# A change to a kernel

A Trainium2 kernel in raw Bass. Each change is traced through the code before it is run; then its result is given, and at the end why.

## The inputs

From the reference program:

~~~python
kernel_name = 'mk_vit_tower_d1_tok_img256_r4_ccaee5'
~~~

The reference program's inputs, by name, type and shape:

~~~text
x: float32 [4, 64, 56, 56]
L0_tok_w1: float32 [192, 64]
L0_tok_b1: float32 [192]
L0_tok_w2: float32 [64, 64]
L0_tok_b2: float32 [64]
L0_tok_pos_emb: float32 [7, 7]
L0_attn_Wq: float32 [64, 64]
L0_attn_Wk: float32 [64, 64]
L0_attn_Wv: float32 [64, 64]
L0_ffn_Wr: float32 [64, 8]
L0_ffn_br: float32 [8]
L0_ffn_W1: float32 [8, 64, 128]
L0_ffn_b1: float32 [8, 128]
L0_ffn_W2: float32 [8, 128, 64]
L0_ffn_b2: float32 [8, 64]
L0_ffn_gamma: float32 [64]
L0_ffn_beta: float32 [64]
~~~

## The kernel

This version passes the check below. Parts that the changes do not touch are left out, as marked.

~~~python
import math
import numpy as np
import concourse.bass as bass
from concourse import mybir
from contextlib import ExitStack
F32 = mybir.dt.float32
F16 = mybir.dt.float16
BF16 = mybir.dt.bfloat16
I32 = mybir.dt.int32
LOW = F16
ALU = mybir.AluOpType
ACT = mybir.ActivationFunctionType
AX = mybir.AxisListType
B, C, HT = 4, 64, 56
WS, NH = 4, 8
WT = WS * WS
NTOK = HT * HT
NW = HT // WS
NPAIR = NW * NW // 2
TILES = -(-NTOK // 128)
UT = 5
UPB = TILES // UT
UNITS = B * UPB
# ... lines 24 to 27 left out
HFL = (NTOK - (UPB - 1) * UTOK) // 2
# ... lines 29 to 73 left out
def vit_tower(nc, x, wts, Wq, Wk, Wv, Wr, br, experts, gamma, beta, cst, out, tok):
    ctx = ExitStack()
    with ctx:
# ... lines 77 to 81 left out
        bank = [two[:, 512 * (i - 3):512 * (i - 3) + 512] if i in (3, 4) else ctx.enter_context(nc.psum_tensor(f"bank{i}", [128, 512], F32)) for i in range(8)]
# ... lines 83 to 105 left out
        def cut(n, dt=F32):
# ... lines 107 to 126 left out
        ln_q = sb("ln_q", [128, UT * C])
# ... lines 128 to 143 left out
        yo = [cut(UT * C).rearrange("p (t c) -> p t c", c=C) for _ in range(2)]
        y2 = [cut(UT * C) for _ in range(2)]
        w2f = ln_q[:, 0:C]
# ... lines 147 to 153 left out
        ln_s3 = [ln_s, cut(6 * UT)]
        ln_c3 = [ln_c[:, :], cut(UT * C)]
# ... lines 156 to 165 left out
        gar, ber = (sb(n, [128, C]) for n in ("gar", "ber"))
        ones = sb("ones", [128, 128])
        S = {n: sem(n) for n in (
# ... lines 169 to 207 left out
            "root_ready",
            "tokens_normed",
            "tokens_transposed",
            "tokens_t_copied",
            "window_phase_done",
            "last_values_moved",
            "glob_weights_centred",
            "glob_products_ready",
            "product_max_ready",
            "product_part_ready",
            "job_computed",
            "job_used",
            "query_high",
            "maxima_ready",
            "energies_ready",
            "exp_ready",
            "step_added",
            "sums_copied",
            "expert_input_ready",
            "expert_input_transposed",
            "expert_input_t_copied",
            "router_step_vector",
            "router_step_tensor",
            "logits_shifted",
            "router_exp_ready",
            "gelu_loaded",
            "second_weights_ready",
            "hidden_sums_ready",
            "hidden_ready",
            "expert_sums_ready",
            "expert_sums_copied",
            "expert_out_ready",
            "expert_out_read",
# ... lines 241 to 246 stand in the diff
        )}
        block = ctx.enter_context(nc.Block())
        class Chain:
            def __init__(self, eng, name):
                self.eng, self.sem, self.n = eng, S[name], 0
            def __call__(self, ins, lag=0, meanwhile=None):
                self.n += 1
                ins.then_inc(self.sem, 1)
                if meanwhile:
                    meanwhile()
                if self.n > lag:
                    self.eng.wait_ge(self.sem, self.n - lag)
            def mark(self, ins):
                self.n += 1
                ins.then_inc(self.sem, 1)
                return self.n
            def done(self, n):
                self.eng.wait_ge(self.sem, n)
        def halves(ap):
            return ap.rearrange("p (n q) -> p n q", q=WT)
        def bc(ap, shape):
            return ap.to_broadcast(shape)
        def tk(ap, c=C):
            return ap.rearrange("p (t c) -> p t c", c=c)
        def half(i):
            return HFL if i % UPB == UPB - 1 else HF
        def unit_tiles(u):
            return slice(u * UT, u * UT + UT)
        PAIRS = UT * NKC
        LEAD = 5
        UNIT_ORDER = ("XXEEEEEVVFMMMVVEVEEVXEEVM"
                      "MMVVVEEEEEVVMMEQEVVMMMVVE"
                      "VMEVEEEVTEEVMMMEVVVXXVV")
# ... lines 280 to 372 left out
                        act, end = start + 410, start + 530
                        exp_end[i, n] = end + HANDOVER_NS
                    elif kind == "M":
                        dve, end = start + 603, start + 685
                    elif kind == "L":
                        dve, end = start + 943, start + 484
                    elif kind == "Q":
                        act = max(act, done + 100) + 360
                        start = max(dve, act + 140)
                        dve, end = start + 400, start + 480
                    elif kind == "T":
                        dve, end = start + 412, start + 483
                        shifted[i] = end + HANDOVER_NS
                    else:
                        dve, end = start + (500, 1110)[part], start + (500, 580)[part]
                    free[k] = end + HANDOVER_NS
            return choice
        bank_of = bank_order()
        job_of, njobs = {}, 0
        for kind, i, n in global_work:
            for part in range(0 if kind == "E" else WRITES[kind]):
                job_of[kind, i, n, part] = njobs
                njobs += 1
        STAGES = 8
        def unit_of(it, stage):
            u = it - stage
            return u if 0 <= u < UNITS else None
        def bands_needed(u):
            b, s_ = u // UPB, u % UPB
            return NW * b + min(NW, -(-UP * (s_ + 1) // (NW // 2)))
        def band_rows(u):
            s_ = u % UPB
            return list(range(8 * UT * s_ // NW, min(NW, 8 * UT * (s_ + 1) // NW)))
# ... lines 406 to 411 stand in the diff
        def _(sp):
            def load_x(b):
                head = HEAD_ROWS if b == 0 else 0
                image = []
                for hf in range(2):
                    off = 4 * (1 - hf)
                    image.append(raw[b % 2][64 * hf:64 * hf + 64, off:off + HT * RW].rearrange("p (r c) -> p r c", c=RW))
                    if head:
                        sp.dma_start(image[hf][:, 0:head, 0:HT], x[b, :, 2:2 + head, :]).then_inc(S["image_head_loaded"], 16)
                for hf, im in enumerate(image):
                    sp.dma_start(im[:, head:HT - 2, 0:HT], x[b, :, 2 + head:HT, :]).then_inc(S[f"image_loaded{b % 2}"], 16)
                    sp.dma_start(im[:, HT - 2:HT, 0:HT], x[b, :, 0:2, :]).then_inc(S[f"image_loaded{b % 2}"], 16)
            sp.dma_start(wt[:, :], wts).then_inc(S["win_weights_loaded"], 16)
            load_x(0)
            load_x(1)
            for d, s in ((wq2, Wq), (wk2, Wk), (wv2, Wv)):
                for hf in range(2):
                    sp.dma_start(d[:, 64 * hf:64 * hf + 64], s).then_inc(S["glob_weights_loaded"], 16)
            sp.dma_start(wr[:, :], Wr).then_inc(S["glob_weights_loaded"], 16)
            sp.dma_start(brr[:, :], br.to_broadcast([B, NE])).then_inc(S["glob_weights_loaded"], 16)
            sp.dma_start(gar[:, :], gamma.to_broadcast([128, C])).then_inc(S["glob_weights_loaded"], 16)
            sp.dma_start(ber[:, :], beta.to_broadcast([128, C])).then_inc(S["glob_weights_loaded"], 16)
            for b in range(2, B):
                sp.wait_ge(S["band_ordered"], NW * (b - 1))
                load_x(b)
            for b in range(B):
                sp.wait_ge(S["tokens_normed"], (b + 1) * UPB)
                sp.wait_ge(S["last_values_moved"], 16 * b + 1)
                sp.dma_start(xvd[64:128, b, :], xv[0:64, (b + 1) * TILES - 1, :]).then_inc(S["last_values_moved"], 16)
            sp.wait_ge(S["window_phase_done"], 1)
            sp.wait_ge(S["expert_chosen"], 2)
            for b in range(B):
                for k in range(2):
# ... lines 445 to 461 stand in the diff
        @block.gpsimd
        def _(g):
            ch = Chain(g, "gpsimd_chain")
            for b in range(B):
                ch(g.memset(xw[:, b * UPB * UC + NPAIR * WT:(b + 1) * UPB * UC], 0.0))
            ch(g.memset(ones[:, :], 1.0))
            g.memset(xvd[:, :, :], 0.0).then_inc(S["last_values_moved"], 1)
            ch(g.memset(nhalf[:, :], -0.5))
            ch(g.memset(valid[:, :], 1.0))
            ch(g.memset(valid[64:128, UT - 1:UT], 0.0))
            ch(g.memset(xv[:, :, 63:64], 1.0))
            ch(g.memset(xv.rearrange("p (b t) c -> p b t c", b=B)[64:128, :, TILES - 1, 63:64], 0.0))
            g.wait_ge(S["consts_loaded"], 16)
            g.tensor_copy(id16[:, :], ident).then_inc(S["setup_done"], 1)
            g.wait_ge(S["setup_done"], 1)
            def wrap(b, r0=0, r1=HT):
                if r1 < HT:
                    g.wait_ge(S["image_head_loaded"], 32)
                else:
                    g.wait_ge(S[f"image_loaded{b % 2}"], 64 * (b // 2 + 1))
                rows = raw[b % 2][64:128, 0:HT * RW].rearrange("p (r c) -> p r c", c=RW)
                ch(g.tensor_copy(rows[:, r0:r1, HT:HT + 2], rows[:, r0:r1, 0:2]))
            def order(b, wi):
                band = raw[b % 2][:, 6 + wi * WS * RW:6 + (wi + 1) * WS * RW].rearrange("p (i c) -> p i c", c=RW)
                src = band[:, :, 0:56].rearrange("p i (m q) -> p m i q", q=8)[:, :, :, 0:4]
                at0 = b * UPB * UC + wi * (NW // 2) * WT
                dst = xw[:, at0:at0 + (NW // 2) * WT].rearrange("p (m i q) -> p m i q", i=WS, q=WS)
                g.tensor_copy(dst, src).then_inc(S["band_ordered"], 1)
                g.wait_ge(S["band_ordered"], NW * b + wi + 1)
            def s_shift(u):
                g.wait_ge(S["scores_max_ready"], 2 * u + 2)
                s = s1.rearrange("p (n k) -> p n k", k=WT)
                g.tensor_tensor(s, s, bc(mx.rearrange("p (n o) -> p n o", o=1), [128, UT * NH, WT]), ALU.subtract).then_inc(S["scores_shifted"], 1)
                g.wait_ge(S["scores_shifted"], u + 1)
            def scale_tokens(u):
                y = ln_s[:, 4 * UT:5 * UT]
                g.wait_ge(S["root_ready"], u + 1)
                if u % UPB == UPB - 1:
                    ch(g.tensor_tensor(y, y, valid[:, :], ALU.mult))
                xvu = xv[:, unit_tiles(u), 0:63]
                g.tensor_tensor(xvu, tk(ln_c[:, :])[:, :, 0:63], bc(y.rearrange("p (t o) -> p t o", o=1), [128, UT, 63]), ALU.mult).then_inc(S["tokens_scaled"], 1)
                if u >= 1:
                    g.wait_ge(S["tokens_transposed"], u)
                if u % UPB == UPB - 1:
                    ch(g.tensor_copy(xnu[:, :, 63:128:64], bc(valid[:, :].rearrange("p (t o) -> p t o", o=1), [128, UT, 2])))
                elif u % UPB == 0 and u:
# ... lines 508 to 513 left out
            def root(n, stats):
                var, y = (stats[:, k * UT:(k + 1) * UT] for k in (3, 4))
                g.wait_ge(S["variance_ready"], n + 1)
                g.tensor_tensor(y, var, nhalf[:, :], ALU.pow).then_inc(S["root_ready"], 1)
            wrap(0, 0, HEAD_ROWS)
            for wi in range(NW):
# ... lines 520 to 522 left out
                if wi == 5:
                    g.wait_ge(S["win_weights_loaded"], NW1)
                    g.tensor_tensor(bias[:, :, :], cs[:, C_EDGE:C_EDGE + TILES * WT].rearrange("p (t k) -> p t k", k=WT),
                                    bc(posq.rearrange("p (o k) -> p o k", o=1), [128, TILES, WT]), ALU.add).then_inc(S["setup_done"], 1)
                    g.wait_ge(S["setup_done"], 2)
            for it in range(UNITS + STAGES):
                u = unit_of(it, 1)
                if u is not None:
                    b, s_ = u // UPB + 1, u % UPB
                    if b < B:
                        if s_ == 0:
                            wrap(b)
                        for wi in range(3 * s_, min(NW, 3 * s_ + 3)):
                            order(b, wi)
                u = unit_of(it, 2)
                if u is not None:
                    s_shift(u)
                u = unit_of(it, 5)
                if u is not None:
                    root(u, ln_s[:, :])
                    scale_tokens(u)
            def add_beta(i):
                g.wait_ge(S["expert_input_ready"], i + 1)
                hu = h[:, unit_tiles(i), :]
                ch(g.tensor_tensor(hu, hu, bc(ber[:, :].rearrange("p (o c) -> p o c", o=1), [128, UT, C]), ALU.add))
            g.wait_ge(S["glob_weights_loaded"], NW2)
            for i in range(UNITS - 2):
                root(UNITS + i, ln_s[:, :])
                add_beta(i)
            root(2 * UNITS - 2, ln_s[:, :])
            add_beta(UNITS - 2)
            root(2 * UNITS - 1, ln_s[:, :])
            add_beta(UNITS - 1)
            def out_rest(u):
                g.wait_ge(S["out_normed"], u + 1)
                y3 = tk(y2[u % 2])
                ch(g.tensor_tensor(y3, y3, bc(gar[:, :].rearrange("p (o c) -> p o c", o=1), [128, UT, C]), ALU.mult))
                if u >= 2:
# ... lines 561 to 570 stand in the diff
            a.dma_start(cs[:, :], cst).then_inc(S["consts_loaded"], 16)
            a.wait_ge(S["win_weights_loaded"], NW1)
            a.wait_ge(S["consts_loaded"], 16)
            ch(a.activation(bqs[:, :], bqc, ACT.Copy, scale=float(1 / math.sqrt(C / NH))))
            def out_t_copy(u):
                a.wait_ge(S["win_out_transposed"], u + 1)
                if u >= 1:
                    a.wait_ge(S["projection_ready"], u)
                a.activation(ots, bank[7][:, 0:384], ACT.Copy).then_inc(S["win_out_t_copied"], 1)
            def place_queries(u):
                a.wait_ge(S["queries_projected"], u + 1)
                if u >= 2:
                    a.wait_ge(S["win_scores_ready"], u - 1)
                for hf in range(2):
                    r = slice(64 * hf, 64 * hf + 64)
                    a.activation(qb[u % 2][r, :, 16 * hf:16 * hf + 16], halves(bank[0][r, 0:UC]), ACT.Identity,
                                 bias=bqs[r, :], scale=float(1 / math.sqrt(C / NH))).then_inc(S["queries_placed"], 1)
            def probs_t_copy(u):
                a.wait_ge(S["probs_transposed"], u + 1)
                if u >= 1:
                    a.wait_ge(S["win_out_ready"], u)
                a.activation(pts.rearrange("p n (w k) -> p n w k", k=WT)[:, :, 0::2, :],
                             two[:, 0:UTOK].rearrange("p (n w k) -> p n w k", w=2, k=WT), ACT.Copy).then_inc(S["probs_t_copied"], 1)
            def bias_keys(u):
                a.wait_ge(S["keys_projected"], u + 1)
                if u >= 1:
                    a.wait_ge(S["key_head_masked"], 8 * u)
                a.activation(kk, bank[1][:, 0:UC], ACT.Identity, bias=bkc).then_inc(S["keys_biased"], 1)
            def win_exp(u):
                a.wait_ge(S["scores_shifted"], u + 1)
                if u >= 1:
                    a.wait_ge(S["probs_transposed"], u)
                a.activation(pn, s1, ACT.Exp).then_inc(S["win_exp_ready"], 1)
            def tokens_t_copy(u):
# ... lines 605 to 665 left out
                    exponentials(i, n)
            unnorm(UNITS - 1)
            for j, (src, dst, n) in enumerate(((3, 4, NE), (3, 4, NE), (17, 18, 2))):
                a.wait_ge(S["logits_shifted"], j + 1)
                a.activation(rt[0:B, 8 * dst:8 * dst + n], rt[0:B, 8 * src:8 * src + n], ACT.Exp).then_inc(S["router_exp_ready"], 1)
            a.activation(gelu1, nhalf[:, 0:1], ACT.Gelu).then_inc(S["gelu_loaded"], 1)
            def input_t_copy(u):
                a.wait_ge(S["expert_input_transposed"], u + 1)
                if u >= 2:
                    a.wait_ge(S["hidden_sums_ready"], 4 * (u - 1))
                a.activation(xt3[u % 2], bank[0][:, 0:HF], ACT.Copy).then_inc(S["expert_input_t_copied"], 1)
            def hidden(u):
                if u >= 2:
                    a.wait_ge(S["expert_sums_ready"], u - 1)
                for k in range(2):
                    for side in range(2):
                        n = 2 * k + side
                        a.wait_ge(S["hidden_sums_ready"], 4 * u + n + 1)
                        bk_ = 2 * (u // UPB) + k
                        a.activation(hs[u % 2][k][:, HF * side:HF * side + HF], bank[2 + n][:, 0:HF], ACT.Gelu, bias=chosen[:, bk_, X_B1:X_B1 + 1])\
                            .then_inc(S["hidden_ready"], 1)
            def sums_copy(u):
                a.wait_ge(S["expert_sums_ready"], u + 1)
                a.wait_ge(S["second_weights_ready"], 3 * (u // UPB) + 3)
                if u >= 2:
                    a.wait_ge(S["expert_out_ready"], u - 1)
                a.activation(ys[u % 2], bank[1][:, 0:HF], ACT.Identity, bias=b2t[:, 2 * (u // UPB) + 1:2 * (u // UPB) + 2]).then_inc(S["expert_sums_copied"], 1)
            input_t_copy(0)
            input_t_copy(1)
            for u in range(UNITS):
                hidden(u)
                if u >= 1:
                    sums_copy(u - 1)
# ... lines 699 to 707 stand in the diff
        def _(t):
            t.wait_ge(S["win_weights_loaded"], NW1)
            t.wait_ge(S["consts_loaded"], 16)
            t.wait_ge(S["setup_done"], 1)
            t.wait_ge(S["buffers_zeroed"], 1)
            t.wait_ge(S["value_bias_ready"], 1)
            t.matmul(bank[7][:, 0:C], an[0:C, :], w2b[0:C, 0:C], start=True, stop=True).then_inc(S["value_bias_projected"], 1)
            def keys(u):
                t.wait_ge(S["band_ordered"], bands_needed(u))
                if u >= 1:
                    t.wait_ge(S["keys_biased"], u)
                t.matmul(bank[1][:, 0:UC], wkb, xw[:, u * UC:(u + 1) * UC], start=True, stop=True).then_inc(S["keys_projected"], 1)
            def queries(u):
                if u >= 3:
                    t.wait_ge(S["win_out_picked"], u - 2)
                t.matmul(bank[0][:, 0:UC], wqb, xw[:, u * UC:(u + 1) * UC], start=True, stop=True).then_inc(S["queries_projected"], 1)
            def values_of_unit(u):
                if u >= 1:
                    t.wait_ge(S["values_copied"], 2 * u)
                if u >= 6:
                    t.wait_ge(S["tokens_t_copied"], u - 5)
                for j in range(UT):
                    for odd in range(2):
                        l = t.matmul(bank[2][64 * odd:64 * odd + 64, C * j:C * j + C], xw[:, u * UC + 64 * j:u * UC + 64 * j + 64],
                                     wvb[:, C * odd:C * odd + C], start=True, stop=True)
                l.then_inc(S["values_projected"], 1)
            def repeat_values(u):
                t.wait_ge(S["values_copied"], 2 * u + 2)
                if u >= 2:
                    t.wait_ge(S["probs_t_copied"], u - 1)
                if u >= 1:
                    t.wait_ge(S["values_placed"], 4 * u)
                for j in range(4):
# ... lines 741 to 789 left out
            def tokens_turn(u):
# ... lines 791 to 794 left out
                for i in range(UT):
                    dst = bank[2][:, :].bitcast(F16)[:, i * 128:i * 128 + 128]
                    if u % UPB * UT + i < UPRIGHT:
                        l = t.transpose(dst, xnu[:, i, :], id16[:, :])
                    else:
                        t.transpose(dst[0:64], xnu[:, i, 64:128], id16[:, :])
                        l = t.transpose(dst[64:128], xnu[:, i, 0:64], id16[:, :])
# ... lines 802 to 848 left out
            def q_max(i, n):
# ... lines 850 to 853 left out
                for side in range(2):
                    r = slice(64 * side, 64 * side + 64)
                    c0 = (i // UPB * TILES + UPRIGHT * side) * 128 + kc * KC
                    t.matmul(pair[side][:, 0:KC], qh[i % 3][r, tt * 128:tt * 128 + 128], xt[r, c0:c0 + KC], start=True, stop=True).then_inc(S["job_computed"], 1)
            def q_max_rest(i):
                bk_ = freed("L", i, 0)
                c0 = (i // UPB * TILES + UPRIGHT) * 128 + NKC * KC
# ... lines 861 to 893 left out
            def energies(i, k):
                if k == 0:
                    t.wait_ge(S["job_used"], job_of["T", i, 1, 0] + 1)
                kt = i // UPB * TILES + k
# ... lines 898 to 912 left out
            def values(i, k):
                s = i * TILES + k
                kt = i // UPB * TILES + k
# ... lines 916 to 918 left out
                if k == TILES - 1:
                    b = i // UPB
                    t.wait_ge(S["last_values_moved"], 16 * (b + 1) + 1)
                    for hf, w in enumerate((xv[:, kt, :], xvd[:, b, :])):
                        l = t.matmul(bank[4][64 * hf:64 * hf + 64, 0:half(i)], w, p32[s % NP][:, 0:half(i)], start=False, stop=True)
                    l.then_inc(S["step_added"], 1)
                    return
                for hf in range(2):
                    l = t.matmul(bank[4][64 * hf:64 * hf + 64, 0:half(i)], xv[:, kt, :], p32[s % NP][:, HF * hf:HF * hf + half(i)], start=k == 0, stop=k == TILES - 1)
                l.then_inc(S["step_added"], 1)
            for kind, i, n in global_work:
                if kind == "E":
                    energies(i, n)
                elif kind == "V":
                    values(i, n)
                elif kind == "M":
                    q_max(i, n)
                elif kind == "L":
                    q_max_rest(i)
                elif kind == "Q":
                    q_proj(i, n)
                elif kind == "T":
                    max_rows(i, n)
                elif kind == "F":
                    finish(i)
                elif kind == "X":
                    tokens_turn(i)
            def keep_warm(bk_, n):
                for _ in range(n):
                    t.matmul(bk_[:, 0:HF], xt[:, 0:128], xt[:, 0:HF], start=True, stop=True)
            t.wait_ge(S["exp_ready"], 2 * UNITS * TILES)
            t.wait_ge(S["expert_input_ready"], UNITS - 1)
            for b in range(B - 1):
# ... lines 952 to 958 stand in the diff
            t.wait_ge(S["router_step_vector"], 1)
            t.matmul(bank[6][0:B, 16:16 + NE], acc3t[0:64, :], wr[:, :], start=True, stop=True).then_inc(S["router_step_tensor"], 1)
            keep_warm(bank[2], 8)
            t.wait_ge(S["router_step_vector"], 2)
            t.matmul(bank[6][0:B, 32:32 + NE], ones[0:B, 0:B], rt[0:B, 0:NE], start=True, stop=True).then_inc(S["router_step_tensor"], 1)
            keep_warm(bank[2], 36)
            t.wait_ge(S["router_step_vector"], 3)
            t.matmul(bank[6][:, 64:64 + 2 * B], ones[0:B, :], gates[0:B, :], start=True, stop=True).then_inc(S["router_step_tensor"], 1)
            def turn_last(u):
                if u >= 1:
                    t.wait_ge(S["expert_input_t_copied"], u)
                for side in range(2):
                    r = slice(64 * side, 64 * side + 64)
                    t.matmul(bank[0][r, 256:HF], x3[:, u * UT + 4, :], ident[:, r], start=True, stop=True)
            def turn(u):
                for j in range(2):
                    pair = x3[:, u * UT + 2 * j:u * UT + 2 * j + 2, :].rearrange("p t c -> p (t c)")
                    l = t.transpose(bank[0][:, 128 * j:128 * j + 128], pair, ident)
                l.then_inc(S["expert_input_transposed"], 1)
            def first(u):
                t.wait_ge(S["expert_input_t_copied"], u + 1)
                if u % UPB == 0:
                    t.wait_ge(S[f"expert_loaded{u // UPB}"], 32)
                for k in range(2):
                    for side in range(2):
                        n = 2 * k + side
                        if u >= 1:
                            t.wait_ge(S["hidden_ready"], 4 * (u - 1) + n + 1)
                        r = slice(64 * side, 64 * side + 64)
                        t.matmul(bank[2 + n][:, 0:HF], chosen[r, 2 * (u // UPB) + k, X_W1:X_W1 + NF], xt3[u % 2][r, :], start=True, stop=True).then_inc(S["hidden_sums_ready"], 1)
            def second(u):
                if u % UPB == 0:
                    t.wait_ge(S["second_weights_ready"], 3 * (u // UPB) + 3)
# ... lines 992 to 994 left out
                for k in range(2):
                    for side in range(2):
                        l = t.matmul(bank[1][64 * side:64 * side + 64, 0:HF], w2s[:, 2 * (u // UPB) + k, :], hs[u % 2][k][:, HF * side:HF * side + HF],
# ... lines 998 to 1013 left out
            for u in range(UNITS + 2):
# ... lines 1015 to 1018 left out
                if u == 0:
                    keep_warm(bank[7], 10)
# ... lines 1021 to 1028 left out
        def _(v_):
# ... lines 1030 to 1032 left out
            def norm_stage(n, j, src, dst, masked, signal=None, meanwhile=None):
                s, m, q, var, y = (ln_s[:, k * UT:(k + 1) * UT] for k in range(5))
                c3, q3 = tk(ln_c[:, :]), tk(ln_q[:, :])
                if j == 0:
                    ch(v.tensor_reduce(s, src, AX.X, ALU.add), 0, meanwhile)
                    ch(v.tensor_scalar(m, s, 1.0 / C, None, ALU.mult), 0, meanwhile)
                elif j == 1:
                    ch(v.tensor_tensor(c3, src, bc(m.rearrange("p (t o) -> p t o", o=1), [128, UT, C]), ALU.subtract), 0, meanwhile)
                elif j == 2:
                    ch(v.tensor_tensor(q3, c3, c3, ALU.mult), 0, meanwhile)
                elif j == 3:
                    ch(v.tensor_reduce(q, q3, AX.X, ALU.add), 0, meanwhile)
                elif j == 4:
                    v.tensor_scalar(var, q, 1.0 / C, EPS, ALU.mult, ALU.add).then_inc(S["variance_ready"], 1)
                else:
                    v.wait_ge(S["root_ready"], n + 1)
                    if masked:
                        ch(v.tensor_tensor(y, y, valid[:, :], ALU.mult))
                    n = dst.shape[-1]
                    l = v.tensor_tensor(dst, c3[:, :, 0:n], bc(y.rearrange("p (t o) -> p t o", o=1), [128, UT, n]), ALU.mult)
# ... lines 1053 to 1056 left out
            def split(src, dst, n):
                ch(v.tensor_copy(dst[:, :, 0:n], src[:, :, 0:n]))
                return v.tensor_tensor(dst[:, :, C:C + n], src[:, :, 0:n], dst[:, :, 0:n], ALU.subtract)
# ... lines 1060 to 1067 left out
            def product_max():
                v.wait_ge(S["glob_products_ready"], 2)
                ch(v.tensor_scalar(wvx[:, 0:64], bank[1][:, 128:192], float(C) ** -0.5, None, ALU.mult))
                ch(v.tensor_tensor(wvx[:, 64:66], cs[:, C_ID + 63:C_ID + 65], cs[:, C_ID + 127:C_ID + 129], ALU.add))
# ... lines 1072 to 1077 left out
            def product_parts():
# ... lines 1079 to 1081 left out
                ch(v.tensor_scalar(an[:, :], an[:, :], sc[:, 2:3], None, ALU.mult))
# ... lines 1083 to 1096 left out
            for n, b_ in enumerate(vb):
                l = v.tensor_copy(b_[:, :, C:C + NH], bc(cs[:, C_BLOCK:C_BLOCK + NH].rearrange("p (o h) -> p o h", o=1), [128, 2 * UP, NH]))
# ... lines 1099 to 1103 left out
            ch(v.tensor_reduce(w2m[:, :, C:WO], w2m[:, :, 0:C], AX.X, ALU.add))
            v.tensor_scalar(w2m[:, :, C:WO], w2m[:, :, C:WO], 1.0 / C, None, ALU.mult).then_inc(S["output_mean_ready"], 1)
            v.wait_ge(S["value_bias_projected"], 1)
            ch(v.tensor_tensor(b2r, bank[7][:, 0:C], b2r, ALU.add))
            ch(v.tensor_reduce(b2m, b2r, AX.X, ALU.add))
            v.tensor_scalar(b2m, b2m, 1.0 / C, None, ALU.mult).then_inc(S["residual_ready"], 1)
            def biased_scores(u):
# ... lines 1111 to 1115 left out
                t0 = u % UPB * UT
                for i, n in ((0, 4), (1, 1)):
                    dst = s1[:, 512 * i:512 * i + 128 * n].rearrange("p (t h k) -> p t h k", h=NH, k=WT)
                    src = bank[5 + i][:, 0:128 * n].rearrange("p (t h k) -> p t h k", h=NH, k=WT)
                    bb = bc(bias[:, t0 + 4 * i:t0 + 4 * i + n, :].rearrange("p t (o k) -> p t o k", o=1), [128, n, NH, WT])
                    l = v.tensor_tensor(dst, src, bb, ALU.add)
# ... lines 1122 to 1130 left out
            def residual(u):
                v.wait_ge(S["projection_ready"], u + 1)
                hu = h[:, unit_tiles(u), :]
                pr = bank[7][:, 0:UT * WO].rearrange("p (t c) -> p t c", c=WO)
                v.tensor_scalar(m_.rearrange("p (t o) -> p t o", o=1), pr[:, :, C:WO], b2m, None, ALU.add).then_inc(S["means_ready"], 1)
                v.tensor_tensor(hu, pr[:, :, 0:C],
                                bc(b2r.rearrange("p (o c) -> p o c", o=1), [128, UT, C]), ALU.add).then_inc(S["residual_ready"], 1)
            def out_scale(u):
                v.wait_ge(S["win_out_ready"], u + 1)
                sums = bank[0][:, 0:UT * (C + NH)].rearrange("p (t c) -> p t c", c=C + NH)
                return ch.mark(v.reciprocal(tk(rden, NH), sums[:, :, C:C + NH]))
            def normed_out(u, scaled):
# ... lines 1143 to 1146 left out
                v.tensor_tensor(o[:, 0:UT * C].rearrange("p (t h d) -> p t h d", h=NH, d=8), sums[:, :, 0:C].rearrange("p t (h d) -> p t h d", d=8),
                                bc(rden.rearrange("p (t h o) -> p t h o", h=NH, o=1), [128, UT, NH, 8]), ALU.mult).then_inc(S["win_out_picked"], 1)
            def head_key(u, hh):
                v.tensor_scalar(km[:, :, hh, :], halves(kk), cs[:, C_HEAD + hh:C_HEAD + hh + 1], None, ALU.mult).then_inc(S["key_head_masked"], 1)
            s_, m_, q_, var_ = (ln_s[:, k * UT:(k + 1) * UT] for k in range(4))
            c3_, q3_ = tk(ln_c[:, :]), tk(ln_q[:, :])
            def local_round(it):
# ... lines 1154 to 1164 left out
                if ul is not None:
                    hu = h[:, unit_tiles(ul), :]
# ... lines 1167 to 1174 left out
                if ul is not None:
# ... lines 1176 to 1179 left out
                    centred = ch.mark(v.tensor_tensor(c3_, hu, bc(m_.rearrange("p (t o) -> p t o", o=1), [128, UT, C]), ALU.subtract))
# ... lines 1181 to 1183 left out
                if ul is not None:
                    ch.done(centred)
                    squared = ch.mark(v.tensor_tensor(q3_, c3_, c3_, ALU.mult))
                masks(2)
                if ul is not None:
                    ch.done(squared)
                    summed = ch.mark(v.tensor_reduce(q_, q3_, AX.X, ALU.add))
                masks(4)
                if ul is not None:
                    ch.done(summed)
                    v.tensor_scalar(var_, q_, 1.0 / C, EPS, ALU.mult, ALU.add).then_inc(S["variance_ready"], 1)
# ... lines 1195 to 1222 left out
            def q_shift(i, n):
# ... lines 1224 to 1226 left out
                v.tensor_tensor(qh[i % 3][32:64, c], out_bank("T", i, n)[32 + 64 * n:64 + 64 * n, 0:w], qh[i % 3][32:64, c], ALU.add).then_inc(S["job_used"], 1)
            def top(i):
# ... lines 1229 to 1232 left out
                v.tensor_scalar(zm[:, :, 63:64], mq.rearrange("p (t o) -> p t o", o=1), -1.0, None, ALU.mult).then_inc(S["maxima_ready"], 1)
            def close(i):
                a3_ = tk(att)
                rd3 = rd.rearrange("p (t o) -> p t o", o=1)
                for part, tt, n in ((0, 3, 2), (1, 0, 3)):
# ... lines 1238 to 1240 left out
                    v.tensor_tensor(a3_[:, tt:tt + n, :], pr[:, :, 0:C], bc(rd3[:, tt:tt + n, :], [128, n, C]), ALU.mult).then_inc(S["job_used"], 1)
                v.wait_ge(S["job_used"], job_of["F", i, 0, 1] + 1)
                hu = h[:, unit_tiles(i), :]
                ch(v.tensor_tensor(hu, hu, a3_, ALU.add))
            def close_norm(i, j):
                norm_stage(UNITS + i, j, h[:, unit_tiles(i), :], x3[:, unit_tiles(i), :], i % UPB == UPB - 1, S["expert_input_ready"])
            def image_sums(i):
                b = i // UPB
                v.wait_ge(S["expert_input_ready"], i + 1)
                dst = ln_q[:, 0:C] if i % UPB else acc3[:, b, :]
                ch(v.tensor_reduce(dst, x3[:, unit_tiles(i), :].rearrange("p t c -> p c t"), AX.X, ALU.add))
                if i % UPB:
                    ch(v.tensor_tensor(acc3[:, b, :], acc3[:, b, :], dst, ALU.add))
            for kind, i, n in global_work:
# ... lines 1255 to 1268 left out
                elif kind == "V" and i >= 1:
# ... lines 1270 to 1276 left out
                    elif (r, k) == (3, GROUP - 1) and (i - 1) // UPB < B - 1:
# ... lines 1278 to 1281 left out
            v.tensor_scalar(acc3t[0:64, :], bank[4][0:64, 384:384 + B], 1.0 / NTOK, None, ALU.mult).then_inc(S["router_step_vector"], 1)
            v.wait_ge(S["router_step_tensor"], 2)
            R = lambda j, n=NE: rt[0:B, 8 * j:8 * j + n]
            ch(v.tensor_tensor(R(1), bank[6][0:B, 16:16 + NE], brr[:, :], ALU.add))
            def softmax(src, dst, k):
# ... lines 1287 to 1289 left out
                ch(v.tensor_reduce(R(5, 1), R(4), AX.X, ALU.add))
                ch(v.reciprocal(R(6, 1), R(5, 1)))
                return v.tensor_scalar(dst, R(4), R(6, 1), None, ALU.mult)
# ... lines 1293 to 1295 left out
            ch(v.tensor_scalar(R(9), R(7), CAPACITY / NTOK, 1.0, ALU.mult, ALU.min))
            ch(v.tensor_tensor(R(9), R(9), R(0), ALU.mult))
# ... lines 1298 to 1300 left out
            for k in range(2):
                hot = R(12 + k)
                ch(v.scalar_tensor_tensor(R(14), R(1), R(10)[:, k:k + 1], rank, ALU.is_equal, ALU.mult))
                ch(v.tensor_reduce(R(15, 1), R(14), AX.X, ALU.max))
                v.tensor_scalar(chosen_at[:, k:k + 1], R(15, 1), -1.0, float(NE), ALU.mult, ALU.add).then_inc(S["expert_chosen"], 1)
                if k == 0:
                    ch(v.tensor_scalar(hot, rank, R(15, 1), None, ALU.is_equal))
                    ch(v.scalar_tensor_tensor(R(1), hot, -2.0, R(1), ALU.mult, ALU.add))
            v.tensor_scalar(R(17, 2), R(10)[:, 0:2], R(10)[:, 0:1], None, ALU.subtract).then_inc(S["logits_shifted"], 1)
            v.wait_ge(S["router_exp_ready"], 3)
            ch(v.tensor_reduce(R(5, 1), R(18, 2), AX.X, ALU.add))
            ch(v.reciprocal(R(6, 1), R(5, 1)))
            ch(v.tensor_scalar(R(19, 2), R(18, 2), R(6, 1), None, ALU.mult))
            diag = bc(cs[0:B, C_DIAG:C_DIAG + B].rearrange("p (b o) -> p b o", o=1), [B, B, 2])
            v.tensor_tensor(gates[0:B, :].rearrange("p (b k) -> p b k", k=2), bc(R(19, 2).rearrange("p (o k) -> p o k", o=1), [B, B, 2]), diag, ALU.mult)\
                .then_inc(S["router_step_vector"], 1)
            v.wait_ge(S["router_step_tensor"], 4)
            ch(v.tensor_copy(gate, bank[6][:, 64:64 + 2 * B]))
            def weigh(b):
                v.wait_ge(S[f"expert_loaded{b}"], 32)
                w = chosen[:, 2 * b:2 * b + 2, X_W2:X_W2 + 2 * C].rearrange("p n (w c) -> p n w c", c=C)
                ch(v.tensor_reduce(expert_mean.rearrange("p (n w) -> p n w", w=2), w, AX.X, ALU.add))
                ch(v.tensor_scalar(expert_mean, expert_mean, 1.0 / C, None, ALU.mult))
                for k in range(2):
                    n = 2 * b + k
                    gt = gate[:, n:n + 1]
                    v.tensor_scalar(w2s[:, n, :], chosen[:, n, X_W2:X_W2 + C], expert_mean[:, 2 * k:2 * k + 1], gt, ALU.subtract, ALU.mult).then_inc(S["second_weights_ready"], 1)
                    ch(v.tensor_scalar(b2t[:, n:n + 1], chosen[:, n, X_B2T:X_B2T + 1], expert_mean[:, 2 * k + 1:2 * k + 2], gt, ALU.subtract, ALU.mult))
                v.tensor_tensor(b2t[:, 2 * b + 1:2 * b + 2], b2t[:, 2 * b:2 * b + 1], b2t[:, 2 * b + 1:2 * b + 2], ALU.add).then_inc(S["second_weights_ready"], 1)
            weigh(0)
            def norm_tail(u):
                y = ln_s3[u % 2][:, 4 * UT:5 * UT]
                v.wait_ge(S["root_ready"], 2 * UNITS + u + 1)
                if u >= 2:
                    v.wait_ge(S["out_ready"], u - 1)
                v.tensor_tensor(tk(y2[u % 2]), tk(ln_c3[u % 2]), bc(y.rearrange("p (t o) -> p t o", o=1), [128, UT, C]), ALU.mult)\
                    .then_inc(S["out_normed"], 1)
            for u in range(UNITS):
                if u // UPB + 1 < B and u % UPB == 2:
                    weigh(u // UPB + 1)
                v.wait_ge(S["expert_out_ready"], u + 1)
                if u >= 2:
                    v.wait_ge(S["out_normed"], u - 1)
                q, var = (ln_s3[u % 2][:, k * UT:(k + 1) * UT] for k in (2, 3))
                c3, q3 = tk(ln_c3[u % 2]), tk(ln_q[:, :])
                l = v.tensor_tensor(c3, bank[6 + u % 2][:, 0:UT * C].rearrange("p (t c) -> p t c", c=C), x3[:, unit_tiles(u), :], ALU.add)
                l.then_inc(S["expert_out_read"], 1)
                v.wait_ge(S["expert_out_read"], u + 1)
                ch(v.tensor_tensor(q3, c3, c3, ALU.mult))
                ch(v.tensor_reduce(q, q3, AX.X, ALU.add))
# ... lines 1351 to 1364 stand in the diff
    from concourse.bass_utils import run_bass_kernel_spmd as run
    a = {k: np.asarray(v) for k, v in i.items()}
    w1 = a["L0_tok_w1"].reshape(C, 3, C)
    b1 = a["L0_tok_b1"].reshape(C, 3)
    he = np.arange(C).reshape(C // NH, NH).T.reshape(-1)
    wts = np.zeros((128, W_END), a["x"].dtype)
    for hf in range(2):
        r = slice(64 * hf, 64 * hf + 64)
        for c, m in ((W_Q, w1[:, 0]), (W_K, w1[:, 1])):
            wts[r, c + 64 * hf:c + 64 * hf + 64] = m.T
        wts[r, W_O + WO * hf:W_O + WO * hf + C] = a["L0_tok_w2"].T
        wts[r, W_BQ], wts[r, W_BK] = b1[:, 0], b1[:, 1]
        heads = w1[he, 2].T.reshape(C, 4, 2, 8)
        for odd in range(2):
            wts[r, W_V + 64 * odd + 32 * hf:W_V + 64 * odd + 32 * hf + 32] = heads[:, :, odd].reshape(C, 32)
    wts[0:C, W_BV] = b1[he, 2]
    wts[:, W_B2:W_B2 + C] = a["L0_tok_b2"]
    for q in range(WT):
        wts[q::WT, W_POS:W_POS + WT] = a["L0_tok_pos_emb"][3 - q // WS:7 - q // WS, 3 - q % WS:7 - q % WS].reshape(-1)
    experts = np.zeros((NE, 128, X_END), a["x"].dtype)
    for hf in range(2):
        experts[:, 64 * hf:64 * hf + 64, X_W1:X_W1 + NF] = a["L0_ffn_W1"]
    experts[:, :, X_W2:X_W2 + C] = a["L0_ffn_W2"]
    experts[:, :, X_B2:X_B2 + C] = a["L0_ffn_b2"][:, None, :]
    experts[:, :, X_B1] = a["L0_ffn_b1"]
    experts[:, :, X_B2T] = np.tile(a["L0_ffn_b2"], (1, 2))
    given = {
        "x": a["x"], "wts": wts, "Wq": a["L0_attn_Wq"], "Wk": a["L0_attn_Wk"], "Wv": a["L0_attn_Wv"],
        "Wr": a["L0_ffn_Wr"], "br": a["L0_ffn_br"].reshape(1, NE), "experts": experts, "gamma": a["L0_ffn_gamma"].reshape(1, C), "beta": a["L0_ffn_beta"].reshape(1, C), "cst": constants(),
    }
    nc = bacc.Bacc("TRN2", target_bir_lowering=False, num_devices=1)
    arrays, args = {}, []
    for name in _W:
# ... lines 1398 to 1400 left out
    args.append(nc.dram_tensor("tokens", (B, TILES * 128, C), F32, kind="Internal").ap())
# ... lines 1402 to 1404 left out
~~~

## The check

Each version is built for the chip and then run in the instruction-level simulator with its race detector on. The run must end, and the outputs must be finite and agree with the reference within bounds. A version can fail by a data race, a semaphore race, a deadlock, NaN or inf, wrong values, a read of memory that it has not written, or a refusal by the build. The simulator fills memory that was never written with NaN and refuses most reads of bytes that still belong to an earlier tile.

## Change 1, to the kernel above

~~~diff
--- before.py
+++ after.py
@@ -241,6 +241,8 @@
             "out_normed",
             "out_ready",
             "out_stored",
+            "last_out_ready",
+            "last_tokens_out0", "last_tokens_out1",
             "image_head_loaded",
             "image_loaded0", "image_loaded1",
             "tokens_out0", "tokens_out1",
@@ -406,6 +408,8 @@
         def band(b, a_):
             return (out[b].rearrange("(a i b j) c -> a b i (j c)", a=NW, i=WS, b=NW)[a_],
                     tok[b].rearrange("(n i j) c -> n i (j c)", i=WS, j=WS)[a_ * NW:(a_ + 1) * NW])
+        def unit_rows(u):
+            return tok[u // UPB].rearrange("(t p) c -> p t c", p=128)[:, u % UPB * UT:u % UPB * UT + UT, :]
         def out_bank(kind, i, n, part=0):
             return bank[bank_of[kind, i, n, part]]
         @block.sync
@@ -445,17 +449,22 @@
                     e = sp.value_load(chosen_at[b:b + 1, k:k + 1], min_val=0, max_val=NE - 1)
                     sp.dma_start(chosen[:, 2 * b + k, :], experts[bass.ds(e, 1)].rearrange("e p c -> p (e c)")).then_inc(S[f"expert_loaded{b}"], 16)
             def bands(u):
-                sp.wait_ge(S[f"tokens_out{u % 2}"], 16 * (u // 2 + 1))
-                for a_ in band_rows(u)[0::2 if u == UNITS - 1 else 1]:
+                if u < UNITS - 2:
+                    sp.wait_ge(S[f"tokens_out{u % 2}"], 16 * (u // 2 + 1))
+                else:
+                    sp.wait_ge(S["last_tokens_out0"], 16)
+                for a_ in band_rows(u):
                     dst, src = band(u // UPB, a_)
                     sp.dma_start(dst, src).then_inc(S["out_stored"], 16)
-            for u in range(UNITS):
+            for u in range(UNITS - 2):
                 sp.wait_ge(S["out_ready"], u + 1)
-                dst = tok[u // UPB].rearrange("(t p) c -> p t c", p=128)[:, u % UPB * UT:u % UPB * UT + UT, :]
-                sp.dma_start(dst, yo[u % 2]).then_inc(S[f"tokens_out{u % 2}"], 16)
-                if 1 <= u < UNITS - 1:
+                sp.dma_start(unit_rows(u), yo[u % 2]).then_inc(S[f"tokens_out{u % 2}"], 16)
+                if 1 <= u < UNITS - 3:
                     bands(u - 1)
-            bands(UNITS - 1)
+            sp.wait_ge(S["last_out_ready"], 2)
+            sp.dma_start(unit_rows(UNITS - 2), yo[UNITS % 2]).then_inc(S["last_tokens_out0"], 16)
+            for u in (UNITS - 3, UNITS - 2):
+                bands(u)
             sp.wait_ge(S["out_stored"], 16 * B * NW)
         NW1 = 16
         NW2 = 16 * (6 + 4)
@@ -561,10 +570,13 @@
                     g.wait_ge(S[f"tokens_out{u % 2}"], 16 * (u // 2))
                 g.tensor_tensor(yo[u % 2], y3, h[:, unit_tiles(u), :], ALU.add).then_inc(S["out_ready"], 1)
                 g.wait_ge(S["out_ready"], u + 1)
-            for u in range(UNITS):
+            for u in range(UNITS - 2):
                 root(2 * UNITS + u, ln_s3[u % 2])
                 if u >= 1:
                     out_rest(u - 1)
+            root(3 * UNITS - 2, ln_s3[UNITS % 2])
+            root(3 * UNITS - 1, ln_s3[1 - UNITS % 2])
+            out_rest(UNITS - 3)
         @block.scalar
         def _(a):
             ch = Chain(a, "scalar_chain")
@@ -699,9 +711,16 @@
                 if u + 2 < UNITS:
                     input_t_copy(u + 2)
             sums_copy(UNITS - 1)
-            for u in (UNITS - 2, UNITS - 1):
-                a.wait_ge(S[f"tokens_out{u % 2}"], 16 * (u // 2 + 1))
-                for a_ in band_rows(u)[1::2] if u == UNITS - 1 else band_rows(u):
+            a.wait_ge(S["last_out_ready"], 1)
+            a.dma_start(unit_rows(UNITS - 1), tk(ln_c3[1])).then_inc(S["last_tokens_out1"], 16)
+            for u in (UNITS - 4, UNITS - 1):
+                if u == UNITS - 1:
+                    a.wait_ge(S["last_tokens_out0"], 16)
+                    a.wait_ge(S["last_tokens_out1"], 16)
+                else:
+                    a.wait_ge(S["tokens_out1"], 16 * (u // 2))
+                    a.wait_ge(S["tokens_out0"], 16 * (u // 2 + 1))
+                for a_ in band_rows(u):
                     dst, src = band(B - 1, a_)
                     a.dma_start(dst, src).then_inc(S["out_stored"], 16)
         @block.tensor
@@ -952,7 +971,7 @@
                 t.matmul(bank[4][0:64, 384 + b:385 + b], acc3[:, b, :], ones[:, 0:1], start=True, stop=True)
             for i in range(TILES):
                 if i == TILES - UT:
-                    keep_warm(bank[2], 18)
+                    keep_warm(bank[2], 7)
                     t.wait_ge(S["expert_input_ready"], UNITS)
                 l = t.matmul(bank[4][0:64, 383 + B:384 + B], x3[:, (B - 1) * TILES + i, :], ones[:, 0:1], start=i == 0, stop=i == TILES - 1)
             l.then_inc(S["router_step_tensor"], 1)
@@ -1351,14 +1370,19 @@
                 v.tensor_scalar(var, q, 1.0 / C, EPS, ALU.mult, ALU.add).then_inc(S["variance_ready"], 1)
                 if u >= 1:
                     norm_tail(u - 1)
+            gains = bc(gar[:, :].rearrange("p (o c) -> p o c", o=1), [128, UT, C])
             u = UNITS - 1
-            norm_tail(u)
+            y3, y = tk(ln_q[:, :]), ln_s3[1][:, 4 * UT:5 * UT]
+            v.wait_ge(S["root_ready"], 3 * UNITS)
+            ch(v.tensor_tensor(y3, tk(ln_c3[1]), bc(y.rearrange("p (t o) -> p t o", o=1), [128, UT, C]), ALU.mult))
+            ch(v.tensor_tensor(y3, y3, gains, ALU.mult))
+            v.tensor_tensor(tk(ln_c3[1]), y3, h[:, unit_tiles(u), :], ALU.add).then_inc(S["last_out_ready"], 1)
+            u = UNITS - 2
+            y3 = tk(y2[0])
             v.wait_ge(S["out_normed"], u + 1)
-            y3 = tk(y2[u % 2])
-            ch(v.tensor_tensor(y3, y3, bc(gar[:, :].rearrange("p (o c) -> p o c", o=1), [128, UT, C]), ALU.mult))
-            v.wait_ge(S[f"tokens_out{u % 2}"], 16 * (u // 2))
-            v.wait_ge(S["out_ready"], u)
-            v.tensor_tensor(yo[u % 2], y3, h[:, unit_tiles(u), :], ALU.add).then_inc(S["out_ready"], 1)
+            ch(v.tensor_tensor(y3, y3, gains, ALU.mult))
+            v.wait_ge(S["tokens_out0"], 16 * (u // 2))
+            v.tensor_tensor(yo[0], y3, h[:, unit_tiles(u), :], ALU.add).then_inc(S["last_out_ready"], 1)
 _W = ["x", "wts", "Wq", "Wk", "Wv", "Wr", "br", "experts", "gamma", "beta", "cst"]
 def kernel(**i):
     import concourse.bacc as bacc
~~~

### Trace

1. The hunks in order.
   - Semaphore list: adds `last_out_ready`, `last_tokens_out0` and `last_tokens_out1`.
   - `unit_rows(u)`: names the DRAM slice of `tok` that the sync block used to compute inline.
   - Sync: the loop stops at `UNITS - 2`, `bands` gets a second wait, unit 18 is stored from `yo[UNITS % 2]`, then bands of units 17 and 18.
   - gpsimd: the loop stops at `UNITS - 2`, then two `root` calls and `out_rest(UNITS - 3)`.
   - Scalar: stores unit 19 from `ln_c3[1]`, then bands of units 16 and 19.
   - Tensor: `keep_warm(bank[2], 18)` becomes 7.
   - Vector tail: finishes unit 19 through `ln_q` into `ln_c3[1]`, then unit 18 through `y2[0]` into `yo[0]`.

2. Constants. TILES = 25, UPB = 5, UNITS = 20, NW = 14. `band_rows` for s = 0 to 4 gives [0,1], [2,3,4], [5,6,7], [8,9,10], [11,12,13]. A band is 224 tokens and a unit 640. In image 3, units 15 to 19 are s = 0 to 4. Bands 2–4 (tokens 448–1119) read units 15 and 16. Bands 5–7 (1120–1791) read 16 and 17. Bands 8–10 (1792–2463) read 17 and 18. Bands 11–13 (2464–3135) read 18 and 19.

3. Is every band stored once? In the sync loop, u = 1 gives `bands(0)`, u = 16 gives `bands(15)`, and u = 17 fails `1 <= u < UNITS - 3`. The tail gives 17 and 18; scalar gives 16 and 19, `band(B - 1, a_)` being right because 16 // 5 = 3. All 20 units are present, 56 bands, so `sp.wait_ge(S["out_stored"], 16 * B * NW)` asks for 896 and receives exactly 896.

4. Totals of the shared semaphores. `tokens_out0` now counts units 0, 2, … 16: nine stores, 144. `tokens_out1` counts 1, 3, … 17: also 144. `out_ready` ends at 18 and `out_normed` at 19. The largest waits are `out_ready` 18 (sync at u = 17), `out_normed` 19 (vector tail) and 144 on both token semaphores. None asks for more than is given.

5. Can two stores in flight fill one token semaphore early? The Trainium skill's DMA page warns that engine completions of a later DMA can fill an earlier DMA's count. Unit 17's store follows `out_ready` 18, which follows `out_rest(17)`, and that waits `tokens_out1` for 16 * 8 = 128, so unit 15 has landed before unit 17 is issued. Unit 16 stands likewise behind 128 on `tokens_out0`. Each last store has a semaphore of its own. Counts identify their stores.

6. Sync `bands(17)` waits only `tokens_out1` for 16 * 9 = 144, yet band 5 starts at token 1120, inside unit 16 (640–1279). `bands(16)` has moved to scalar, so sync lost its direct wait on unit 16. Is that landing ordered at all? Before it, sync executes `sp.wait_ge(S["last_out_ready"], 2)`. The second increment is the vector add into `yo[0]`, which follows `v.wait_ge(S["tokens_out0"], 16 * (u // 2))` with u = 18: 144, unit 16 landed. The order is therefore carried from unit 16's store through vector to sync.

7. `bands(18)` waits `last_tokens_out0` 16 for unit 18; unit 17 was waited one call earlier on the same engine. Earlier trips: `bands(1)` at u = 2 waits `tokens_out1` 16, and unit 0 was waited by `bands(0)`; `bands(8)` at u = 9 waits `tokens_out0` 80, with unit 7 behind `bands(7)`.

8. Scalar. For u = 16 it waits `tokens_out1` 128 (unit 15) and `tokens_out0` 144 (unit 16), the two units bands 2–4 need. For u = 19 it waits both new token semaphores, covering 18 and 19. `last_out_ready` 1 must mean the unit 19 add: both increments are on VectorE, a strict FIFO queue, and a chained multiply with a wait lies between them.

9. Final gpsimd trips. At u = 17: `root(57)`, then `out_rest(16)`. Afterwards `root(58, ln_s3[0])` needs variance 59 and `root(59, ln_s3[1])` needs variance 60, then `out_rest(17)`. Slots match units 18 and 19 by parity.

10. Does moving `root(59)` ahead of `out_rest(17)` close a cycle? Vector at u = 18 signals variance 59, then `norm_tail(17)` waits root 58 and `out_ready` 16; both come from gpsimd work already passed. At u = 19 it waits `out_normed` 18, its own, signals variance 60, then `norm_tail(18)` waits root 59 and `out_ready` 17, the latter from `out_rest(16)`. So variance 60 does not depend on `out_rest(17)`. `out_rest(17)` then needs `out_normed` 18 and `tokens_out1` 128, both reachable. The tail's 144 on `tokens_out0` needs sync's trip u = 16, which needs `out_ready` 17. No loop forms.

11. Unit 19's buffers. `ln_c3[1]` was written by the add with x3, closed by `v.wait_ge(S["expert_out_read"], u + 1)`. `ln_q` was last read by `ch(v.tensor_reduce(q, q3, ...))`, whose chain wait precedes the new write. `y` is written by gpsimd and waited at `root_ready` 60, the full count. The closing add overwrites `ln_c3[1]` only after the chained first product has finished reading it. Scalar's DMA then reads it behind `last_out_ready` 1, and nothing printed writes it later.

12. Unit 18's buffers. `y2[0]` is rewritten by `norm_tail(18)` after `out_ready` 17, when gpsimd has finished unit 16; the tail reads it after `out_normed` 19. `y2[1]` stays with unit 17, because `norm_tail(19)` is gone. `yo[0]` is written after 144, when unit 16's store has read it, and sync stores it after `last_out_ready` 2.

13. Who orders `gar` and `h` for vector? gpsimd waits `glob_weights_loaded` and runs the chained `add_beta(19)` before any of the last roots, and vector waits root 60. Both are covered.

14. Values and legality. Unit 19 computes centred times root, times gamma, plus `h`, as before, in 32-bit SBUF tiles from partition 0. `tk(ln_c3[1])` is [128, 5, 64], the shape of `unit_rows(19)`. DMA from ACT is an allowed issuer. No SBUF is added. The full semaphore list is partly left out, so the total cannot be formed; growth is three.

15. The shorter `keep_warm` writes throwaway sums to `bank[2]`, and no wait counts those matmuls.

16. Weighing. No access was found without an order and no wait without enough increments. The riskiest is `bands(17)` reading unit 16's tokens with no direct wait; the vector line `v.wait_ge(S["tokens_out0"], 16 * (u // 2))` ahead of `last_out_ready` 2 closes it. The forecast is a pass.

Verdict before the run: it passes the check (chance of passing: 88 in 100).

### Result

The version passed the check. It also gave the right result on a Trainium2 chip.

## Why change 1 passed

A near version failed with a data race:

~~~text
RaceCondition: Single-core race (core 0)
READ(tokens) without proper synchronization with prior op WRITE(tokens) that updates last_tokens_out0 to 16, but this READ only waited on last_tokens_out0 >= 0. Both are SDMA packets (numbered per (queue, engine) ring, over the whole run, in the order their producers registered them): prior is packets on HWDGE queue of SP (qSPDynamicHW) engines 0,1,2,3,4,5,6,7,8,9,10,11,12,13,14,15 (#103 on engine 0); current is packets on HWDGE queue of Activation (qActDynamicHW) engines 0,1,2,3,4,5,6,7,8,9,10,11,12,13 (#5 on engine 0): different DMA queues, and nothing but a waited semaphore orders packets a [cut]
[cut]
~~~

From that version to this one:

~~~diff
--- before.py
+++ after.py
@@ -714,6 +714,11 @@
             a.wait_ge(S["last_out_ready"], 1)
             a.dma_start(unit_rows(UNITS - 1), tk(ln_c3[1])).then_inc(S["last_tokens_out1"], 16)
-            for u, landed in ((UNITS - 4, "tokens_out0"), (UNITS - 1, "last_tokens_out1")):
-                a.wait_ge(S[landed], 16 * (u // 2 + 1) if u < UNITS - 2 else 16)
+            for u in (UNITS - 4, UNITS - 1):
+                if u == UNITS - 1:
+                    a.wait_ge(S["last_tokens_out0"], 16)
+                    a.wait_ge(S["last_tokens_out1"], 16)
+                else:
+                    a.wait_ge(S["tokens_out1"], 16 * (u // 2))
+                    a.wait_ge(S["tokens_out0"], 16 * (u // 2 + 1))
                 for a_ in band_rows(u):
                     dst, src = band(B - 1, a_)
~~~

Scalar now stores bands 11 to 13 of the last image, tokens 2464 to 3135. Unit 18 holds tokens 1920 to 2559 and unit 19 the rest, so band 11 reads rows that two stores on two queues write: sync's `unit_rows(UNITS - 2)` and scalar's own `unit_rows(UNITS - 1)`. The easiest break is to wait only for the store that scalar issued itself. This version executes `a.wait_ge(S["last_tokens_out0"], 16)` as well as `a.wait_ge(S["last_tokens_out1"], 16)`.

The near version waited only `"last_tokens_out1"` before those bands. Its message reports a READ of `tokens` on the Activation queue against a WRITE on the SP queue that raises `last_tokens_out0` to 16, waited at only 0. The band is not named; band 11 is likely, the only scalar band holding unit 18 rows.

The rule, in the message and on the Trainium skill's DMA page, is that only a waited completion semaphore orders DMAs on different queues. The same hunk adds `a.wait_ge(S["tokens_out1"], 16 * (u // 2))`, 128, for unit 15, whose last rows band 2 reads.

The trace in hindsight. Step 8 decided it: it lists units 18 and 19 as the needs of scalar's last bands and finds both waits, and units 15 and 16 for bands 2 to 4 with 128 and 144. Step 2's token ranges recount correctly, as do 896, the totals 144, and roots 58 to 60. 

Step 16 chose `bands(17)` as the riskiest access, closed through vector's 144 on `tokens_out0`; that order holds, but the run that failed broke at scalar's bands of unit 19, which step 8 had closed. The pass settles step 10's question of a cycle and, for the simulator, step 14's partly unseen semaphore list. The chip run gave the right result too.

To carry over. When stores of the last units are split over two issuing queues, compute for each later DRAM read the row range it covers, and require that every store that writes part of it, the other queue's included, is covered by a completion wait.
